# A change to a kernel

A Trainium2 kernel in raw Bass. Each change is traced through the code before it is run; then its result is given, and at the end why.

## The kernel

This version passes the check below. Parts that the changes do not touch are left out, as marked.

~~~python
import concourse.bass as bass
from concourse import mybir
from contextlib import ExitStack
def xattn_ffn(nc: bass.Bass, x, ctx_in, sel_w, sel_mu, imp_center, imp_slope, lora_up, lora_dn,
              bias_w, debias_w, out):
    f32, f16 = mybir.dt.float32, mybir.dt.float16
    ALU = mybir.AluOpType
    ACT = mybir.ActivationFunctionType
    AX = mybir.AxisListType
    P = 128
    B, S, E = x.shape
    CE = ctx_in.shape[2]
    D = 32
    KV = CE // D
    G = E // D // KV
    ST = S // P
    CB = CE // P
    NX, _, NS = sel_w.shape
    EC = E // P
    UNITS = B * KV
    TILES = B * ST
    EPS = 1e-5
    UP = 16.0
    EXP_SCALE = 1.0 / (UP * UP * D ** 0.5)
    SHIFT_UNIT = 4096.0
    NP3 = 3 * D
    STACK = NP3 + 1
    NE = NX * NS
    WC = 2 * NE + NX
# ... lines 30 to 33 left out
    o_scr = nc.dram_tensor("x_attended", [B, S, G, KV, D], f32, kind="Internal").ap()
    def wait(eng, sem, count):
        if not isinstance(count, int) or count > 0:
            eng.wait_ge(sem, count)
    with ExitStack() as keep:
        sem = lambda name: keep.enter_context(nc.semaphore(name))
        ident = keep.enter_context(nc.sbuf_tensor("ident", [P, P], f32))
        ones = keep.enter_context(nc.sbuf_tensor("ones", [P, P], f32))
        power = keep.enter_context(nc.sbuf_tensor("power", [P, 1], f32))
        consts_set, ident_set = sem("consts_set"), sem("ident_set")
# ... lines 44 to 51 stand in the diff
        def load_unit(sp, u):
            b, h, slot = u // KV, u % KV, u % SLOTS
            c, rows = h * D // P, slice(h * D % P, h * D % P + D)
            high = k_scr[b, 0, c, rows]
            sp.dma_start(q_high[:, slot], q_scr[b, 0, h]).then_inc(m_in[slot], 16)
            sp.dma_start(k_high[:, slot], high.unsqueeze(0).to_broadcast([G, D, S])).then_inc(m_in[slot], 16)
# ... lines 58 to 60 left out
            for row, part in enumerate((0, 1, 0)):
                sp.dma_start(k_stack[row * D:(row + 1) * D, slot], k_scr[b, part, c, rows]).then_inc(s_in[slot], 16)
        GROUPS, EARLY = 4, 2
        xa_early = [keep.enter_context(nc.sbuf_tensor(f"xa{i}", [P, ST, E], f32)) for i in range(EARLY)]
        t_in = [sem(f"t_in{i}") for i in range(GROUPS * ST)]
        a_tiles = o_scr.rearrange("b (t p) g h d -> (b t) p (g h d)", p=P)
        kb = lambda name, shape: keep.enter_context(nc.sbuf_tensor(name, shape, f32))
        sel_sb = kb("sel_sb", [P, NX, EC, NS])
        upd_sb = kb("upd_sb", [P, NX, EC, NS])
# ... lines 70 to 73 left out
        w_all = kb("w_all", [P, EC, WC])
        down = kb("down", [P, E])
        mix = kb("mix", [P, ST, P])
        prod_mem = kb("prod_mem", [P, 2 * KV * P])
# ... lines 78 to 85 left out
        with ExitStack() as own:
            sb = lambda name, shape, dt: own.enter_context(nc.sbuf_tensor(name, shape, dt))
            BANKS, SUMS = 3, 3
# ... lines 89 to 91 left out
            probs = sb("probs", [P, 2, ST, G, S], f32)
# ... lines 93 to 96 left out
            HALF = KV // 2
# ... lines 98 to 100 left out
            q_parts = prod_mem[:].bitcast(f16).rearrange("p (l h s) -> p l h s", l=2, h=KV)
            k_parts = sb("k_parts", [P, 2, CB, 2 * P], f16)
            stats = sb("stats", [P, 2, 2, 6], f32)
            mv = sb("mv", [P, 2, 2], f32)
# ... lines 105 to 113 stand in the diff
            xo_in, o_scaled = [sem("xo_in0"), sem("xo_in1")], sem("o_scaled")
            max_scored, reduced, max_turned = sem("max_scored"), sem("reduced"), sem("max_turned")
            shift_made, scored, exped, pv_done = sem("shift_made"), sem("scored"), sem("exped"), sem("pv_done")
            front_done, back_done, den_done = sem("front_done"), sem("back_done"), sem("den_done")
            x_in = [sem("x_in0"), sem("x_in1")]
            stats_done, mv_done, var_ready = sem("stats_done"), sem("mv_done"), sem("var_ready")
            rstd_done, xn_done = sem("rstd_done"), sem("xn_done")
            centred = sem("centred")
# ... lines 122 to 127 stand in the diff
            LEAD = ST + ST // 2
            live = lambda u: 0 <= u < UNITS
            maxima_at = lambda u, t: ((u * ST + t + LEAD) // ST, (t + LEAD) % ST)
            FIRST, PIECES = ST + 1, 3
# ... lines 132 to 146 left out
            bank_of, bank_before, free_at, last_in = {}, {}, [0] * BANKS, [None] * BANKS
            for i, use in enumerate(filled):
                bank = min(range(BANKS), key=lambda b: free_at[b])
                if use[0] == "part" and use[1] >= FIRST and use[2] > 0:
                    bank = bank_of["part", use[1], use[2] - 1]
                bank_of[use] = bank
# ... lines 153 to 158 stand in the diff
                pool.memset(ones[:], 1.0).then_inc(consts_set, 1)
                pool.memset(power[:], -0.5).then_inc(consts_set, 1)
                pool.wait_ge(ident_set, 1)
                pool.affine_select(out=ident[:], in_=ident[:], compare_op=ALU.not_equal, fill=1.0,
                                   base=0, pattern=[[-1, P]], channel_multiplier=1
                                   ).then_inc(consts_set, 1)
                def inverse_root(n):
                    k = n % 2
                    wait(pool, var_ready, n + 1)
                    wait(pool, xn_done, n - 1)
                    pool.tensor_tensor(rstd[:, k:k + 1], var_eps[:, k:k + 1], power[:], ALU.pow
                                       ).then_inc(rstd_done, 1)
# ... lines 171 to 182 left out
                pool.wait_ge(zeroed, 4 + NX)
                for n in range(2, FIRST + 1):
                    inverse_root(n)
                def normalise(u):
                    half, h = u // HALF % 2, u % HALF
                    wait(pool, inv_made, u + 1)
                    wait(pool, o_taken, u + 1)
                    turned_rows = o_t[:, u % 2].rearrange("p (a d) -> p a d", d=D)
                    pool.tensor_tensor(turned_rows, turned_rows,
                                       inv[:, u % 2].unsqueeze(2).to_broadcast([P, S // D, D]),
                                       ALU.mult).then_inc(o_scaled, 1)
                    wait(pool, xo_in[half], 16 * G * HALF * (u // KV + 1))
# ... lines 195 to 201 stand in the diff
                        pool.tensor_tensor(sums[:, (2 * u - 1) % SUMS], probs[:, (u - 1) % 2, 2],
                                           probs[:, (u - 1) % 2, 3], ALU.add).then_inc(back_done, 1)
                    if live(u - 2):
# ... lines 205 to 215 stand in the diff
                    b, t = n // ST, n % ST
                    wait(sp, centred, n - 1)
                    wait(sp, turned, PIECES * (n - 2) + 1)
                    sp.dma_start(xin[:, n % 2, :], x[b, t * P:(t + 1) * P, :]).then_inc(x_in[n % 2], 16)
                    sp.dma_start(cin[:, n % 2, :], ctx_in[b, t * P:(t + 1) * P, :]).then_inc(x_in[n % 2], 16)
                def store_split(n):
                    b, cols = n // ST, slice((n - 1) % ST * P, (n % ST + 1) * P)
                    wait(sp, low_done, PIECES * (n + 1))
                    sp.dma_start(q_scr[b, :, :, :, cols].rearrange("l h p s -> p (l h) s"),
                                 q_parts[:].rearrange("p l h s -> p (l h) s")).then_inc(split_out, 16)
                    sp.dma_start(k_scr[b, :, :, :, cols].rearrange("l h p s -> p (l h) s"),
                                 k_parts[:].rearrange("p l h s -> p (l h) s")).then_inc(split_out, 16)
# ... lines 228 to 235 left out
                def store_half(u):
                    b, half = u // KV, u // HALF % 2
                    wait(sp, o_made, u + 1)
                    for g in range(G):
                        sp.dma_start(o_scr[b, :, g, half * HALF:(half + 1) * HALF, :]
                                     .rearrange("(a c) h d -> c a (h d)", c=D),
                                     o_all[g * D:(g + 1) * D, half].rearrange("c a h d -> c a (h d)")
                                     ).then_inc(a_out[half], 16)
                def load_addend(j, g):
                    b, half = j // 2, j % 2
# ... lines 246 to 255 left out
                sp.dma_start(mu_sb[:], sel_mu.rearrange("n (p c) -> p n c", c=EC)).then_inc(w_in, 16)
                sp.dma_start(deb_sb[:], debias_w.rearrange("n (p c) -> p n c", c=EC)).then_inc(w_in, 16)
# ... lines 258 to 262 left out
                sp.wait_ge(split_out, 64)
                for u in range(SLOTS):
                    load_unit(sp, u)
                sp.wait_ge(zeroed, 3)
# ... lines 267 to 273 stand in the diff
                        if (u + 3) % KV == 0:
                            sp.wait_ge(split_out, 64 * ((u + 3) // KV + 1))
                        load_unit(sp, u + 3)
                    if u % 2 == 0 and (n - 1) % 2 == 1 and FIRST <= n - 1 < TILES:
# ... lines 278 to 288 left out
                    if u == UNITS - KV:
                        sp.wait_ge(prep, 5)
                        for half in range(2):
                            sp.wait_ge(a_out[half], 64 * EARLY)
                        sp.wait_ge(low_done, PIECES * TILES)
                    if UNITS - KV <= u < UNITS:
# ... lines 295 to 302 stand in the diff
                    if t == 0:
                        wait(pe, m_in[u % SLOTS], 16 * 2 * (u // SLOTS + 1))
                    wait(pe, reduced, ST * u + t)
                    for g in range(G):
                        rows = slice(g * D, (g + 1) * D)
                        last = pe.matmul(s_ps[:, g, :], q_high[rows, u % SLOTS, t * P:(t + 1) * P],
                                         k_high[rows, u % SLOTS, :], start=True, stop=True)
                    last.then_inc(max_scored, 1)
# ... lines 311 to 320 left out
                def turn_part(n, i):
# ... lines 322 to 327 left out
                    for c in range(CB if i == 0 else KV // 2):
                        src = cin[:, n % 2] if i == 0 else xn[:, n % 2, (i - 1) * E // 2:i * E // 2]
                        last = pe.transpose(bank[:, c * P:(c + 1) * P], src[:, c * P:(c + 1) * P], ident[:])
# ... lines 331 to 351 left out
                def denominators(u):
                    wait(pe, front_done, u + 1)
                    wait(pe, back_done, u + 1)
                    bank_free("den", u, 0)
                    wait(pe, den_taken, u)
                    for part in range(2):
                        for g in range(G):
                            last = pe.matmul(st_ps[g * D:(g + 1) * D, bank_of["den", u, 0], :], ones[:, 0:D],
                                             sums[:, (2 * u + part) % SUMS, g, :], start=(part == 0), stop=(part == 1))
                    last.then_inc(den_done, 1)
# ... lines 362 to 365 left out
                def turn_down(half):
                    pe.wait_ge(prep, 1)
                    wait(pe, down_copied, half)
                    for i in range(4):
                        last = pe.transpose(o_ps[0:NE, i * P:(i + 1) * P], deg_cols[:, 4 * half + i, :], ident[:])
# ... lines 371 to 382 left out
                for u in range(-AHEAD, UNITS + 2):
                    for t in range(ST):
# ... lines 385 to 392 left out
                        if live(u):
                            score_keys(u, t, 0)
                        if t == 0:
                            if live(u - 1):
# ... lines 397 to 408 stand in the diff
                    act.wait_ge(down_turned, half + 1)
                    act.activation(down[0:NE, :].rearrange("m (p c) -> m c p", c=EC)[:, 4 * half:4 * half + 4, :],
                                   o_ps[0:NE].rearrange("m (c p) -> m c p", p=P), ACT.Copy
                                   ).then_inc(down_copied, 1)
                def copy_constants():
                    act.wait_ge(folded, 1)
                    act.activation(cst[:], o_ps[:, 0:WC + 2 * NX], ACT.Copy).then_inc(cst_done, 1)
                    act.wait_ge(cst_done, 1)
                    act.activation(neg_slope[:], cst[:, WC + NX:], ACT.Copy, scale=-1.0).then_inc(cst_done, 1)
                def make_shift(u):
                    wait(act, max_turned, u + 1)
                    wait(act, shift_in[u % 2], 16 * (u // 2))
                    act.activation(shift[:, u % 2, :], st_ps[0:G * ST, bank_of["max", u, 0], 0:P], ACT.Copy,
                                   scale=-1.0 / SHIFT_UNIT).then_inc(shift_made, 1)
                def centre(n):
                    wait(act, var_ready, n + 1)
                    wait(act, turned, PIECES * (n - 1))
                    act.activation(xn[:, n % 2], xin[:, n % 2, :], ACT.Identity, scale=1.0,
                                   bias=neg_mean[:, n % 2:n % 2 + 1]).then_inc(centred, 1)
# ... lines 428 to 446 left out
                for n in range(FIRST):
                    centre(n)
                    scale_centred(n)
# ... lines 450 to 455 stand in the diff
                        if u % 2 == 0 and whole(tile):
                            scale_centred(tile)
                        if u % 2 == 1 and whole(tile + 1):
                            centre(tile + 1)
                    for t in range(ST):
# ... lines 461 to 468 left out
                        if live(u):
                            s = u % 2
                            wait(act, pv_done, ST * (u - 2) + t + 1)
                            wait(act, front_done if t < ST // 2 else back_done, u - 1)
                            for g in range(G):
# ... lines 474 to 477 left out
                                    centring_pass()
                                wait(act, scored, NSC * u + n + 1)
                                act.activation(probs[:, s, t, g, :], st_ps[:, bank_of["score", u, n], :], ACT.Exp,
# ... lines 481 to 486 stand in the diff
                    dve.wait_ge(w_in, 80)
                    dve.wait_ge(zeroed, 4 + NX)
                    for n, w in enumerate((sel_sb, upd_sb)):
# ... lines 490 to 493 left out
                    dve.tensor_scalar(w_all[:, :, 2 * NE:], mu_sb[:].rearrange("p n c -> p c n"), -2.0, None,
                                      ALU.mult).then_inc(prep, 1)
# ... lines 496 to 514 left out
                def take_denominators(u):
                    wait(dve, den_done, u + 1)
                    wait(dve, inv_made, u)
                    dve.transpose(den_t[:], st_ps[:, bank_of["den", u, 0], :]).then_inc(den_taken, 1)
                def invert(u):
                    wait(dve, den_taken, u + 1)
                    wait(dve, o_made, u - 1)
                    dve.reciprocal(inv[:, u % 2, :], den_t[:, 0:S:D]).then_inc(inv_made, 1)
                def moments(n):
                    first_moments(n)
                    last_moments(n)
# ... lines 526 to 558 left out
                statistics(0)
                for n in range(FIRST):
                    statistics(n + 1)
# ... lines 562 to 568 stand in the diff
                        if live(maxima_at(u, t)[0]):
                            largest(*maxima_at(u, t))
                        if late and t < PIECES:
# ... lines 572 to 577 left out
                            first_moments(n + 1)
                        if early and t == 2:
                            last_moments(n + 1)
# ... lines 581 to 780 stand in the diff
                    wait(dve, z_done, n + 2)
                    dve.tensor_tensor(z_sb[:, 2 * pair:2 * pair + 2, :], z_ps[:, :, 0:WC],
                                      cst[:, 0:WC].unsqueeze(1).to_broadcast([P, 2, WC]), ALU.subtract
                                      ).then_inc(z_read, 1)
# ... lines 785 to 787 left out
                def linker(q, done):
                    count = [done]
                    def link(ins):
                        count[0] += 1
                        ins.then_inc(gate_chain, 1)
                        dve.wait_ge(gate_chain, GATE * q + count[0])
                    return link, count
                def scores(q, k):
# ... lines 796 to 805 stand in the diff
                    link(dve.reciprocal(row(3), row(1)))
                    link(dve.tensor_tensor(row(4), row(2), row(3), ALU.mult))
                    link(dve.tensor_tensor(row(5), row(4), over(cst[:, WC:WC + NX]), ALU.subtract))
                    link(dve.tensor_tensor(row(6), row(5), over(neg_slope[:]), ALU.mult))
                    dve.tensor_scalar_min(row(7), row(6), 87.0).then_inc(e_ready, 1)
                    assert count[0] == ARGS, count
                def gates(q, k):
                    link, count = linker(q, ARGS)
                    dve.wait_ge(e_done, q + 1)
                    link(dve.tensor_scalar_add(row(8), z_e[:], 1.0))
                    link(dve.reciprocal(row(9), row(8)))
                    link(dve.reduce_max(top[:, 0, :], row(9), AX.X))
                    link(dve.tensor_tensor(row(10), row(9), each(top[:, 0, :]), ALU.is_ge))
                    link(dve.tensor_tensor(row(11), row(10), over(rank[:]), ALU.mult))
# ... lines 820 to 826 stand in the diff
                    dve.tensor_scalar_add(x_scale[:, k, :], x_scale[:, k, :], 1.0)
                    dve.tensor_tensor(mix[:, :, 0:NE].rearrange("p t (n s) -> p t n s", n=NX),
                                      z_sb[:, :, NE:2 * NE].rearrange("p t (n s) -> p t n s", n=NX),
                                      mix[:, :, NE:NE + NX].unsqueeze(3).to_broadcast([P, ST, NX, NS]),
                                      ALU.mult).then_inc(mix_done, 1)
# ... lines 832 to 837 stand in the diff
                    for g in range(G):
                        last = dve.scalar_tensor_tensor(out=by_head(x_out[:, t, :], g),
                                                        in0=xa[k][:, t, g * KV * D:(g + 1) * KV * D]
                                                        .rearrange("p (h d) -> p h d", d=D),
                                                        scalar=x_scale[:, k, t:t + 1], in1=by_head(r_ps[:], g),
                                                        op0=ALU.mult, op1=ALU.add)
                    last.then_inc(final, 1)
# ... lines 845 to 867 stand in the diff
                    if before:
                        finish(q - 1, last, 2)
                    if more:
                        gates(q, k)
                    if before:
                        finish(q - 1, last, 3)
# ... lines 874 to 892 left out
~~~

## The check

Each version is built for the chip and then run in the instruction-level simulator with its race detector on. The run must end, and the outputs must be finite and agree with the reference within bounds. A version can fail by a data race, a semaphore race, a deadlock, NaN or inf, wrong values, a read of memory that it has not written, or a refusal by the build. The simulator fills memory that was never written with NaN and refuses most reads of bytes that still belong to an earlier tile.

## Change 1, to the kernel above

~~~diff
--- before.py
+++ after.py
@@ -44,8 +44,9 @@
         SLOTS = 4
         q_stack = keep.enter_context(nc.sbuf_tensor("q_stack", [STACK, SLOTS, G, S], f16))
         k_stack = keep.enter_context(nc.sbuf_tensor("k_stack", [STACK, SLOTS, S], f16))
-        q_high = keep.enter_context(nc.sbuf_tensor("q_high", [P, SLOTS, S], f16))
-        k_high = keep.enter_context(nc.sbuf_tensor("k_high", [P, SLOTS, S], f16))
+        high_mem = keep.enter_context(nc.sbuf_tensor("high_mem", [P, SLOTS * S], f32))
+        highs = high_mem[:].bitcast(f16).rearrange("p (k l s) -> p k l s", k=2, l=SLOTS)
+        q_high, k_high = highs[:, 0], highs[:, 1]
         s_in = [sem(f"s_in{i}") for i in range(SLOTS)]
         m_in = [sem(f"m_in{i}") for i in range(SLOTS)]
         rows_set = sem("rows_set")
@@ -105,9 +106,30 @@
             var_eps = sb("var_eps", [P, 2], f32)
             rstd = sb("rstd", [P, 2], f32)
             neg_mean = sb("neg_mean1", [P, 2], f32)
-            s_ps = own.enter_context(nc.psum_tensor("s_ps", [P, G, S], f32))
-            st_ps = own.enter_context(nc.psum_tensor("st_ps", [P, BANKS, S], f32))
-            o_ps = own.enter_context(nc.psum_tensor("o_ps", [P, S], f32))
+            psum = own.enter_context(nc.psum_tensor("psum", [P, 8, S], f32))
+            s_ps, st_ps, o_ps = psum[:, 0:G], psum[:, G:G + BANKS], psum[:, G + BANKS]
+            tail_mem = probs[:].rearrange("p s t g c -> p s (t g c)")
+            as_tiles = lambda v: v.rearrange("p (t e) -> p t e", e=E)
+            xa = xa_early + [as_tiles(tail_mem[:, s, 0:ST * E]) for s in range(2)]
+            x_out = as_tiles(tail_mem[:, 1, ST * E:2 * ST * E])
+            mixT = tail_mem[:, 0, ST * E:ST * E + ST * P].rearrange("p (t m) -> p t m", t=ST)
+            y = as_tiles(prod_mem[:])
+            yT = high_mem[:].rearrange("p (t c m) -> p t c m", t=2, m=P)
+            stats3 = sb("stats3", [P, 2, 2, 6], f32)
+            mv3 = sb("mv3", [P, GROUPS, ST, 2], f32)
+            var_eps3 = sb("var_eps3", [P, ST], f32)
+            neg_mean3 = sb("neg_mean", [P, ST], f32)
+            rstd3 = sb("rstd3", [P, GROUPS, ST], f32)
+            neg_mr = sb("neg_mr", [P, GROUPS, ST], f32)
+            z_sb = sb("z_sb", [P, ST, WC], f32)
+            sq = sel_sb[:].rearrange("p n c s -> p (n c s)")[:, 0:ST * NE].rearrange("p (t m) -> p t m", t=ST)
+            rows = upd_sb[:].rearrange("p n c s -> p (n c s)")[:, 0:12 * ST * NX].rearrange(
+                "p (j t n) -> p j t n", j=12, t=ST)
+            y_sq = sb("y_sq", [P, 2, ST], f32)
+            top = sb("top", [P, 2, ST], f32)
+            z_e = sb("z_e", [P, ST, NX], f32)
+            x_scale = sb("x_scale", [P, GROUPS, ST], f32)
+            skip_part = sb("skip_part", [P, ST], f32)
             shift_in = [sem("shift_in0"), sem("shift_in1")]
             v_sem = [sem("v_in0"), sem("v_in1")]
             a_out = [sem("a_out0"), sem("a_out1")]
@@ -122,6 +144,12 @@
             turned, high_done, low_done = sem("turned"), sem("high_done"), sem("low_done")
             split_out = sem("split_out")
             o_taken, den_taken, inv_made, o_made = sem("o_taken"), sem("den_taken"), sem("inv_made"), sem("o_made")
+            t_out = [sem(f"t_out{i}") for i in range(ST)]
+            ln_chain, gate_chain = sem("ln_chain"), sem("gate_chain")
+            var_ready3, rstd_done3, y_done = sem("var_ready3"), sem("rstd_done3"), sem("y_done")
+            y_turned, yT_done, z_done = sem("y_turned"), sem("yT_done"), sem("z_done")
+            z_read, e_ready, e_done, mix_done = sem("z_read"), sem("e_ready"), sem("e_done"), sem("mix_done")
+            mix_turned, mixT_done, r_done, final = sem("mix_turned"), sem("mixT_done"), sem("r_done"), sem("final")
             block = own.enter_context(nc.Block())
             NSC = ST * G
             AHEAD = 2
@@ -153,6 +181,15 @@
                 if last_in[bank] is not None:
                     bank_before[use] = last_in[bank]
                 free_at[bank], last_in[bank] = max(i, free_at[bank]) + KEPT[use[0]] + 1, use
+            spare = [i for i in range(BANKS) if i != bank_of["den", UNITS - 1, 0]]
+            y_ps = s_ps.rearrange("p (t c) s -> p t (c s)", t=2).rearrange("p t (c m) -> p t c m", m=P)
+            z_ps = st_ps[:, spare[0]].rearrange("p (t w) -> p t w", t=2)
+            mix_ps = st_ps[:, 1 - spare[0]].rearrange("p (t m) -> p t m", t=ST)
+            r_ps = psum[:, G + BANKS - 1:].rearrange("p a s -> p (a s)")
+            def steps(eng, body):
+                for q in range(B + 1):
+                    body(q, q % GROUPS, q < B, q > 0)
+            o_tiles = out.rearrange("b (t p) e -> (b t) p e", p=P)
             @block.gpsimd
             def _(pool):
                 pool.memset(ident[:], 0.0).then_inc(ident_set, 1)
@@ -195,7 +232,17 @@
                     wait(pool, o_scaled, u + 1)
                     pool.tensor_tensor(o_all[:, half, :, h, :], o_all[:, half, :, h, :], turned_rows,
                                        ALU.add).then_inc(o_made, 1)
+                def row_root(q, k, t):
+                    n = ST * q + t
+                    wait(pool, var_ready3, n + 1)
+                    pool.tensor_tensor(rstd3[:, k, t:t + 1], var_eps3[:, t:t + 1], power[:],
+                                       ALU.pow).then_inc(rstd_done3, 1)
+                    wait(pool, rstd_done3, 2 * n + 1)
+                    pool.tensor_tensor(neg_mr[:, k, t:t + 1], rstd3[:, k, t:t + 1],
+                                       neg_mean3[:, t:t + 1], ALU.mult).then_inc(rstd_done3, 1)
                 for u in range(-AHEAD, UNITS + 2):
+                    if u == UNITS + 1:
+                        row_root(1, 1, 0)
                     if live(u - 1):
                         wait(pool, exped, NSC * u)
                         wait(pool, den_done, u - 1)
@@ -205,11 +252,16 @@
                         normalise(u - 2)
                     if u % 2 == 1 and whole(tile_of(u) + 1):
                         inverse_root(tile_of(u) + 1)
+                    if u == UNITS - 1:
+                        for t in range(ST):
+                            row_root(0, 0, t)
                     if live(u):
                         wait(pool, exped, NSC * u + NSC // 2)
                         wait(pool, den_done, u - 1)
                         pool.tensor_tensor(sums[:, 2 * u % SUMS], probs[:, u % 2, 0], probs[:, u % 2, 1],
                                            ALU.add).then_inc(front_done, 1)
+                for n in range(ST + 1, TILES):
+                    row_root(n // ST, n // ST % GROUPS, n % ST)
             @block.sync
             def _(sp):
                 def load_x(n):
@@ -267,7 +319,7 @@
                 sp.dma_start(down[NE:NE + NX, :], bias_w).then_inc(b_in, 16)
                 sp.dma_start(c_part[0:1, WC:WC + NX], imp_center.rearrange("(o n) -> o n", o=1)).then_inc(b_in, 16)
                 sp.dma_start(c_part[0:1, WC + NX:], imp_slope.rearrange("(o n) -> o n", o=1)).then_inc(b_in, 16)
-                for u in range(-AHEAD, UNITS + 3):
+                for u in range(-AHEAD, UNITS + 2):
                     n = tile_of(u)
                     if SLOTS <= u + 3 < UNITS:
                         wait(sp, scored, NSC * u)
@@ -295,8 +347,33 @@
                         n = u - (UNITS - KV)
                         sp.dma_start(xa_early[n // ST][:, n % ST, :], a_tiles[n]).then_inc(t_in[n], 16)
                 sp.wait_ge(b_in, 48)
-                for half in range(2):
-                    sp.wait_ge(a_out[half], 64 * B)
+                def load(q, k, t):
+                    n = ST * q + t
+                    wait(sp, final, n - GROUPS * ST + 1)
+                    for half in range(2):
+                        sp.wait_ge(a_out[half], 64 * (q + 1))
+                    sp.dma_start(xa[k][:, t, :], a_tiles[n]).then_inc(t_in[ST * k + t], 16)
+                def store(q, t):
+                    n = ST * q + t
+                    sp.wait_ge(final, n + 1)
+                    sp.dma_start(o_tiles[n],
+                                 x_out[:, t, :]).then_inc(t_out[t], 16)
+                def body(q, k, more, before):
+                    for t in range(ST):
+                        if before:
+                            store(q - 1, t)
+                        if EARLY < q + GROUPS - 1 < B:
+                            load(q + GROUPS - 1, (k + GROUPS - 1) % GROUPS, t)
+                for u in (UNITS - 2, UNITS - 1):
+                    sp.wait_ge(pv_done, ST * (u + 1))
+                    sp.wait_ge(back_done, u + 1)
+                    if u == UNITS - 2:
+                        for t in range(ST):
+                            load(EARLY, EARLY, t)
+                store_half(UNITS - 1)
+                steps(sp, body)
+                for t in range(ST):
+                    sp.wait_ge(t_out[t], 16 * B)
             @block.tensor
             def _(pe):
                 def score_rows(u, t):
@@ -397,12 +474,81 @@
                                 gather(u - 1, ST - 1)
                         elif live(u):
                             gather(u, t - 1)
-                        if t == ST - 1 and live(u - 1):
+                        if t == ST - 1 and live(u - 1) and live(u):
                             denominators(u - 1)
                         if t == 2 and live(u + 1):
                             turn_max(u + 1)
                         if live(u):
                             score_keys(u, t, 1)
+                def turn(q, t):
+                    n = ST * q + t
+                    if n == 0:
+                        pe.wait_ge(reduced, ST * UNITS)
+                    wait(pe, y_done, n + 1)
+                    wait(pe, yT_done, n - 1)
+                    for c in range(EC):
+                        last = pe.transpose(y_ps[:, t % 2, c, :], y[:, t % 2, c:E:EC], ident[:])
+                    last.then_inc(y_turned, 1)
+                def project(q, t):
+                    n = ST * q + t
+                    if n == 0:
+                        pe.wait_ge(exped, NSC * UNITS)
+                    wait(pe, yT_done, n + 1)
+                    if t % 2 == 0:
+                        wait(pe, z_read, ST // 2 * q + t // 2)
+                    for c in range(EC):
+                        last = pe.matmul(z_ps[:, t % 2, 0:WC], yT[:, t % 2, c, :], w_all[:, c, :],
+                                         start=(c == 0), stop=(c == EC - 1))
+                    last.then_inc(z_done, 1)
+                def turn_mix(q):
+                    if q == 0:
+                        pe.wait_ge(den_taken, UNITS)
+                        pe.wait_ge(o_taken, UNITS)
+                    wait(pe, mix_done, q + 1)
+                    wait(pe, mixT_done, q)
+                    for t in range(ST):
+                        last = pe.transpose(mix_ps[:, t, :], mix[:, t, :], ident[:])
+                    last.then_inc(mix_turned, 1)
+                def result(q, t):
+                    n = ST * q + t
+                    wait(pe, mixT_done, q + 1)
+                    wait(pe, final, n)
+                    for half in range(2):
+                        last = pe.matmul(r_ps[:, half * 512:(half + 1) * 512], mixT[:, t, :],
+                                         down[:, half * 512:(half + 1) * 512], start=True, stop=True)
+                    last.then_inc(r_done, 1)
+                def body(q, k, more, before):
+                    following = more and not (isinstance(q, int) and q == B - 1)
+                    if not before:
+                        turn(q, 0)
+                        turn(q, 1)
+                        project(q, 0)
+                        turn(q, 2)
+                        project(q, 1)
+                        denominators(UNITS - 1)
+                    if before:
+                        turn_mix(q - 1)
+                        result(q - 1, 0)
+                    if more:
+                        turn(q, 3)
+                        project(q, 2)
+                    if before:
+                        result(q - 1, 1)
+                    if following:
+                        turn(q + 1, 0)
+                    if more:
+                        project(q, 3)
+                    if before:
+                        result(q - 1, 2)
+                    if following:
+                        turn(q + 1, 1)
+                        project(q + 1, 0)
+                    if before:
+                        result(q - 1, 3)
+                    if following:
+                        turn(q + 1, 2)
+                        project(q + 1, 1)
+                steps(pe, body)
             @block.scalar
             def _(act):
                 def copy_down(half):
@@ -450,6 +596,15 @@
                     for i in range(PIECES):
                         high_part(n, i)
                 centre(FIRST)
+                def normalise(q, k, t):
+                    n = ST * q + t
+                    if n == 0:
+                        act.wait_ge(split_out, 64 * B)
+                    wait(act, rstd_done3, 2 * n + 2)
+                    wait(act, y_turned, n - 1)
+                    act.activation(y[:, t % 2, :].rearrange("p (h g d) -> p h g d", h=KV, g=G),
+                                   xa[k][:, t, :].rearrange("p (g h d) -> p h g d", h=KV, g=G),
+                                   ACT.Identity, scale=rstd3[:, k, t:t + 1], bias=neg_mr[:, k, t:t + 1]).then_inc(y_done, 1)
                 for u in range(-AHEAD, UNITS):
                     tile = tile_of(u)
                     def centring_pass():
@@ -481,6 +636,47 @@
                                                scale=EXP_SCALE).then_inc(exped, 1)
                         elif t == 2 and live(u + 1):
                             make_shift(u + 1)
+                        if u == UNITS - 1 and t == 2:
+                            normalise(0, 0, 0)
+                def copy_yT(q, t):
+                    n = ST * q + t
+                    if n == 0:
+                        act.wait_ge(max_scored, ST * UNITS)
+                    wait(act, y_turned, n + 1)
+                    wait(act, z_done, n - 1)
+                    act.activation(yT[:, t % 2], y_ps[:, t % 2], ACT.Copy).then_inc(yT_done, 1)
+                def body(q, k, more, before):
+                    following = more and not (isinstance(q, int) and q == B - 1)
+                    after = (k + 1) % GROUPS
+                    if not before:
+                        normalise(q, k, 1)
+                        copy_yT(q, 0)
+                        normalise(q, k, 2)
+                        copy_yT(q, 1)
+                        normalise(q, k, 3)
+                        copy_yT(q, 2)
+                    if before:
+                        if q == 1:
+                            act.wait_ge(pv_done, ST * UNITS)
+                            act.wait_ge(back_done, UNITS)
+                        wait(act, mix_turned, q)
+                        act.activation(mixT[:], mix_ps[:], ACT.Copy).then_inc(mixT_done, 1)
+                    if following:
+                        normalise(q + 1, after, 0)
+                    if more:
+                        copy_yT(q, 3)
+                    if following:
+                        normalise(q + 1, after, 1)
+                        copy_yT(q + 1, 0)
+                        normalise(q + 1, after, 2)
+                    if more:
+                        wait(act, e_ready, q + 1)
+                        act.activation(z_e[:], rows[:, 7], ACT.Exp).then_inc(e_done, 1)
+                    if following:
+                        copy_yT(q + 1, 1)
+                        normalise(q + 1, after, 3)
+                        copy_yT(q + 1, 2)
+                steps(act, body)
             @block.vector
             def _(dve):
                 def ffn_weights():
@@ -562,7 +758,20 @@
                     for i in range(PIECES):
                         low_part(n, i)
                 ffn_weights()
-                for u in range(-AHEAD, UNITS + 2):
+                LN = 2
+                ARGS, GATE = 7, 15
+                def row_moments(q, k, t):
+                    n, s = ST * q + t, t % 2
+                    wait(dve, t_in[ST * k + t], 16 * (q // GROUPS + 1))
+                    dve.bn_stats(stats3[:, s, 0, :], xa[k][:, t, 0:512])
+                    dve.bn_stats(stats3[:, s, 1, :], xa[k][:, t, 512:1024]).then_inc(ln_chain, 1)
+                    dve.wait_ge(ln_chain, LN * n + 1)
+                    dve.bn_aggr(mv3[:, k, t, :], stats3[:, s]).then_inc(ln_chain, 1)
+                    dve.wait_ge(ln_chain, LN * n + 2)
+                    wait(dve, rstd_done3, 2 * (n - ST) + 2)
+                    dve.tensor_scalar(neg_mean3[:, t:t + 1], mv3[:, k, t, 0:1], -1.0, None, ALU.mult)
+                    dve.tensor_scalar_add(var_eps3[:, t:t + 1], mv3[:, k, t, 1:2], EPS).then_inc(var_ready3, 1)
+                for u in range(-AHEAD, UNITS + 1):
                     n = tile_of(u)
                     early, late = u % 2 == 0 and whole(n + 1), u % 2 == 1 and whole(n)
                     for t in range(ST):
@@ -581,200 +790,10 @@
                         if early and t == 3:
                             variance(n + 1)
                             guard(n + 1)
-                        if t == ST - 1 and live(u - 1):
+                        if t == ST - 1 and live(u - 1) and live(u):
                             take_denominators(u - 1)
-        with ExitStack() as own:
-            sb = lambda name, shape, dt: own.enter_context(nc.sbuf_tensor(name, shape, dt))
-            xa = xa_early + [sb(f"xa{i}", [P, ST, E], f32) for i in range(EARLY, GROUPS)]
-            y = sb("y", [P, 2, E], f32)
-            yT = sb("yT", [P, 2, EC, P], f32)
-            x_out = sb("x_out", [P, ST, E], f32)
-            mixT = sb("mixT", [P, ST, P], f32)
-            stats = sb("stats3", [P, 2, 2, 6], f32)
-            mv = sb("mv3", [P, GROUPS, ST, 2], f32)
-            var_eps = sb("var_eps3", [P, 2], f32)
-            neg_mean = sb("neg_mean", [P, 2], f32)
-            rstd = sb("rstd3", [P, GROUPS, ST], f32)
-            neg_mr = sb("neg_mr", [P, GROUPS, ST], f32)
-            z_sb = sb("z_sb", [P, ST, WC], f32)
-            sq = sb("sq", [P, ST, NE], f32)
-            rows = sb("rows", [P, 12, ST, NX], f32)
-            y_sq = sb("y_sq", [P, 2, ST], f32)
-            top = sb("top", [P, 2, ST], f32)
-            z_e = sb("z_e", [P, ST, NX], f32)
-            x_scale = sb("x_scale", [P, GROUPS, ST], f32)
-            skip_part = sb("skip_part", [P, ST], f32)
-            y_ps = own.enter_context(nc.psum_tensor("y_ps", [P, 2, EC, P], f32))
-            z_ps = own.enter_context(nc.psum_tensor("z_ps", [P, 2, 256], f32))
-            mix_ps = own.enter_context(nc.psum_tensor("mix_ps", [P, ST, P], f32))
-            r_ps = own.enter_context(nc.psum_tensor("r_ps", [P, E], f32))
-            t_out = [sem(f"t_out{i}") for i in range(ST)]
-            ln_chain, gate_chain = sem("ln_chain"), sem("gate_chain")
-            var_ready, rstd_done, y_done = sem("var_ready3"), sem("rstd_done3"), sem("y_done")
-            y_turned, yT_done, z_done = sem("y_turned"), sem("yT_done"), sem("z_done")
-            z_read, e_ready, e_done, mix_done = sem("z_read"), sem("e_ready"), sem("e_done"), sem("mix_done")
-            mix_turned, mixT_done, r_done, final = sem("mix_turned"), sem("mixT_done"), sem("r_done"), sem("final")
-            block = own.enter_context(nc.Block())
-            def steps(eng, body):
-                for q in range(B + 1):
-                    body(q, q % GROUPS, q < B, q > 0)
-            o_tiles = out.rearrange("b (t p) e -> (b t) p e", p=P)
-            @block.sync
-            def _(sp):
-                def load(q, k, t):
-                    n = ST * q + t
-                    wait(sp, final, n - GROUPS * ST + 1)
-                    sp.dma_start(xa[k][:, t, :], a_tiles[n]).then_inc(t_in[ST * k + t], 16)
-                def store(q, t):
-                    n = ST * q + t
-                    sp.wait_ge(final, n + 1)
-                    sp.dma_start(o_tiles[n],
-                                 x_out[:, t, :]).then_inc(t_out[t], 16)
-                def body(q, k, more, before):
-                    for t in range(ST):
-                        if before:
-                            store(q - 1, t)
-                        if EARLY < q + GROUPS - 1 < B:
-                            load(q + GROUPS - 1, (k + GROUPS - 1) % GROUPS, t)
-                for t in range(ST):
-                    load(EARLY, EARLY, t)
-                steps(sp, body)
-                for t in range(ST):
-                    sp.wait_ge(t_out[t], 16 * B)
-            @block.gpsimd
-            def _(pool):
-                def inverse_root(q, k, t):
-                    n = ST * q + t
-                    wait(pool, var_ready, n + 1)
-                    pool.tensor_tensor(rstd[:, k, t:t + 1], var_eps[:, t % 2:t % 2 + 1], power[:],
-                                       ALU.pow).then_inc(rstd_done, 1)
-                    wait(pool, rstd_done, 2 * n + 1)
-                    pool.tensor_tensor(neg_mr[:, k, t:t + 1], rstd[:, k, t:t + 1],
-                                       neg_mean[:, t % 2:t % 2 + 1], ALU.mult).then_inc(rstd_done, 1)
-                for n in range(TILES):
-                    inverse_root(n // ST, n // ST % GROUPS, n % ST)
-            @block.tensor
-            def _(pe):
-                def turn(q, t):
-                    n = ST * q + t
-                    wait(pe, y_done, n + 1)
-                    wait(pe, yT_done, n - 1)
-                    for c in range(EC):
-                        last = pe.transpose(y_ps[:, t % 2, c, :], y[:, t % 2, c:E:EC], ident[:])
-                    last.then_inc(y_turned, 1)
-                def project(q, t):
-                    n = ST * q + t
-                    wait(pe, yT_done, n + 1)
-                    if t % 2 == 0:
-                        wait(pe, z_read, ST // 2 * q + t // 2)
-                    for c in range(EC):
-                        last = pe.matmul(z_ps[:, t % 2, 0:WC], yT[:, t % 2, c, :], w_all[:, c, :],
-                                         start=(c == 0), stop=(c == EC - 1))
-                    last.then_inc(z_done, 1)
-                def turn_mix(q):
-                    wait(pe, mix_done, q + 1)
-                    wait(pe, mixT_done, q)
-                    for t in range(ST):
-                        last = pe.transpose(mix_ps[:, t, :], mix[:, t, :], ident[:])
-                    last.then_inc(mix_turned, 1)
-                def result(q, t):
-                    n = ST * q + t
-                    wait(pe, mixT_done, q + 1)
-                    wait(pe, final, n)
-                    for half in range(2):
-                        last = pe.matmul(r_ps[:, half * 512:(half + 1) * 512], mixT[:, t, :],
-                                         down[:, half * 512:(half + 1) * 512], start=True, stop=True)
-                    last.then_inc(r_done, 1)
-                def body(q, k, more, before):
-                    following = more and not (isinstance(q, int) and q == B - 1)
-                    if not before:
-                        turn(q, 0)
-                        turn(q, 1)
-                        project(q, 0)
-                        turn(q, 2)
-                        project(q, 1)
-                    if before:
-                        turn_mix(q - 1)
-                        result(q - 1, 0)
-                    if more:
-                        turn(q, 3)
-                        project(q, 2)
-                    if before:
-                        result(q - 1, 1)
-                    if following:
-                        turn(q + 1, 0)
-                    if more:
-                        project(q, 3)
-                    if before:
-                        result(q - 1, 2)
-                    if following:
-                        turn(q + 1, 1)
-                        project(q + 1, 0)
-                    if before:
-                        result(q - 1, 3)
-                    if following:
-                        turn(q + 1, 2)
-                        project(q + 1, 1)
-                steps(pe, body)
-            @block.scalar
-            def _(act):
-                def normalise(q, k, t):
-                    n = ST * q + t
-                    wait(act, rstd_done, 2 * n + 2)
-                    wait(act, y_turned, n - 1)
-                    act.activation(y[:, t % 2, :].rearrange("p (h g d) -> p h g d", h=KV, g=G),
-                                   xa[k][:, t, :].rearrange("p (g h d) -> p h g d", h=KV, g=G),
-                                   ACT.Identity, scale=rstd[:, k, t:t + 1], bias=neg_mr[:, k, t:t + 1]).then_inc(y_done, 1)
-                def copy_yT(q, t):
-                    n = ST * q + t
-                    wait(act, y_turned, n + 1)
-                    wait(act, z_done, n - 1)
-                    act.activation(yT[:, t % 2], y_ps[:, t % 2], ACT.Copy).then_inc(yT_done, 1)
-                def body(q, k, more, before):
-                    following = more and not (isinstance(q, int) and q == B - 1)
-                    after = (k + 1) % GROUPS
-                    if not before:
-                        normalise(q, k, 0)
-                        normalise(q, k, 1)
-                        copy_yT(q, 0)
-                        normalise(q, k, 2)
-                        copy_yT(q, 1)
-                        normalise(q, k, 3)
-                        copy_yT(q, 2)
-                    if before:
-                        wait(act, mix_turned, q)
-                        act.activation(mixT[:], mix_ps[:], ACT.Copy).then_inc(mixT_done, 1)
-                    if following:
-                        normalise(q + 1, after, 0)
-                    if more:
-                        copy_yT(q, 3)
-                    if following:
-                        normalise(q + 1, after, 1)
-                        copy_yT(q + 1, 0)
-                        normalise(q + 1, after, 2)
-                    if more:
-                        wait(act, e_ready, q + 1)
-                        act.activation(z_e[:], rows[:, 7], ACT.Exp).then_inc(e_done, 1)
-                    if following:
-                        copy_yT(q + 1, 1)
-                        normalise(q + 1, after, 3)
-                        copy_yT(q + 1, 2)
-                steps(act, body)
-            @block.vector
-            def _(dve):
-                LN = 2
-                ARGS, GATE = 7, 15
-                def moments(q, k, t):
-                    n, s = ST * q + t, t % 2
-                    wait(dve, t_in[ST * k + t], 16 * (q // GROUPS + 1))
-                    dve.bn_stats(stats[:, s, 0, :], xa[k][:, t, 0:512])
-                    dve.bn_stats(stats[:, s, 1, :], xa[k][:, t, 512:1024]).then_inc(ln_chain, 1)
-                    dve.wait_ge(ln_chain, LN * n + 1)
-                    dve.bn_aggr(mv[:, k, t, :], stats[:, s]).then_inc(ln_chain, 1)
-                    dve.wait_ge(ln_chain, LN * n + 2)
-                    wait(dve, rstd_done, 2 * n - 2)
-                    dve.tensor_scalar(neg_mean[:, s:s + 1], mv[:, k, t, 0:1], -1.0, None, ALU.mult)
-                    dve.tensor_scalar_add(var_eps[:, s:s + 1], mv[:, k, t, 1:2], EPS).then_inc(var_ready, 1)
+                        if u * ST + t in range(ST * UNITS - 6, ST * UNITS - 2):
+                            row_moments(0, 0, u * ST + t - (ST * UNITS - 6))
                 def read_z(q, pair):
                     n = ST * q + 2 * pair
                     wait(dve, mix_done, q)
@@ -796,10 +815,10 @@
                     link, count = linker(q, 0)
                     dve.wait_ge(z_read, ST // 2 * (q + 1))
                     dve.tensor_tensor(sq[:], z_sb[:, :, 0:NE], z_sb[:, :, 0:NE], ALU.mult)
-                    dve.wait_ge(rstd_done, 2 * ST * (q + 1))
-                    link(dve.tensor_tensor(y_sq[:, 0, :], mv[:, k, :, 1], rstd[:, k, :], ALU.mult))
+                    dve.wait_ge(rstd_done3, 2 * ST * (q + 1))
+                    link(dve.tensor_tensor(y_sq[:, 0, :], mv3[:, k, :, 1], rstd3[:, k, :], ALU.mult))
                     link(dve.scalar_tensor_tensor(out=y_sq[:, 1, :], in0=y_sq[:, 0, :], scalar=float(E),
-                                                  in1=rstd[:, k, :], op0=ALU.mult, op1=ALU.mult))
+                                                  in1=rstd3[:, k, :], op0=ALU.mult, op1=ALU.mult))
                     link(dve.tensor_tensor(row(1), z_sb[:, :, 2 * NE:], each(y_sq[:, 1, :]), ALU.add))
                     dve.reduce_sum(row(2).rearrange("p t n -> p (t n)"),
                                    sq[:].rearrange("p t (n s) -> p (t n) s", n=NX), AX.X)
@@ -820,7 +839,7 @@
                     dve.tensor_scalar(skip_part[:], top[:, 0, :], -1.0, 1.0, ALU.mult, ALU.add)
                     link(dve.reduce_max(top[:, 1, :], row(11), AX.X))
                     link(dve.tensor_tensor(row(0), row(11), each(top[:, 1, :]), ALU.is_equal))
-                    dve.tensor_tensor(x_scale[:, k, :], skip_part[:], rstd[:, k, :], ALU.mult)
+                    dve.tensor_tensor(x_scale[:, k, :], skip_part[:], rstd3[:, k, :], ALU.mult)
                     wait(dve, mix_turned, q)
                     link(dve.tensor_tensor(mix[:, :, NE:NE + NX], row(0), each(top[:, 0, :]), ALU.mult))
                     dve.tensor_tensor(mix[:, :, ONE_ROW], skip_part[:], neg_mr[:, k, :], ALU.mult)
@@ -832,6 +851,9 @@
                     assert count[0] == GATE, count
                 def finish(q, k, t):
                     n = ST * q + t
+                    if n == 0:
+                        dve.wait_ge(pv_done, ST * UNITS)
+                        dve.wait_ge(back_done, UNITS)
                     wait(dve, r_done, n + 1)
                     wait(dve, t_out[t], 16 * q)
                     by_head = lambda v, g: v.rearrange("p (h g d) -> p g h d", h=KV, g=G)[:, g]
@@ -845,23 +867,24 @@
                 def body(q, k, more, before):
                     following = more and not (isinstance(q, int) and q == B - 1)
                     after, last = (k + 1) % GROUPS, (k - 1) % GROUPS
-                    if not before:
-                        for t in range(ST):
-                            moments(q, k, t)
                     if following:
-                        moments(q + 1, after, 0)
+                        row_moments(q + 1, after, 0)
                     if more:
                         read_z(q, 0)
+                    if not before:
+                        take_denominators(UNITS - 1)
                     if following:
-                        moments(q + 1, after, 1)
+                        row_moments(q + 1, after, 1)
+                    if not before:
+                        invert(UNITS - 1)
                     if before:
                         finish(q - 1, last, 0)
                     if following:
-                        moments(q + 1, after, 2)
+                        row_moments(q + 1, after, 2)
                     if before:
                         finish(q - 1, last, 1)
                     if following:
-                        moments(q + 1, after, 3)
+                        row_moments(q + 1, after, 3)
                     if more:
                         read_z(q, 1)
                         scores(q, k)
~~~

### Trace

1. Hunks in order.
 - q_high and k_high become f16 halves of one f32 `high_mem`.
 - PSUM becomes one `psum` tensor; the tail's xa[2..3], x_out and mixT alias `probs`, y aliases `prod_mem`, yT aliases `high_mem`, sq and rows alias `sel_sb`/`upd_sb`; small tail tensors are added.
 - Tail semaphores are declared beside the first block's, some renamed with a 3.
 - `spare`, y_ps, z_ps, mix_ps, r_ps, `steps` and o_tiles are made.
 - Pool gains `row_root`; SP loses one loop trip and gains the tail; PE, ACT and DVE gain their tails; `denominators(UNITS-1)`, its take and its invert move.
 - The second block, and so the barrier between blocks, goes.

2. Shapes. bn_stats on 0:512 and 512:1024 gives E=1024. Eight 2 KiB banks with G+BANKS+1=8 give S=512, G=4, ST=4, KV=8. high_mem is 2048 f32, or 4096 f16 = 2*4*512; yT is 2*8*128 = 2048. prod_mem is 2*8*128 = 2048 = y's 2*1024. Each `probs` slot is 8192 floats: xa[2+s] takes t=0,1 of slot s, x_out t=2,3 of slot 1, mixT the start of t=2 of slot 0. sq needs 4*NE of 8*NE. rows needs 48*NX of 8*NX*NS, which fits for NS of 6 or more; NS is not printed. The extra SBUF is a few KiB (z_sb mostly), and the total cannot be formed.

3. Does the tail overwrite `probs` while it is read? SP waits `pv_done` >= ST*(UNITS-1) and `back_done` >= UNITS-1 before `load(EARLY,...)` into slot 0, whose last unit is UNITS-2. Pool issues the front sum of a unit before its back sum, and the Trainium skill's PSUM page calls the GpSimd queue strict FIFO; that alone speaks of queue order, yet each core does its own share in order, and back_done fires when all have finished. The next pair of waits, ST*UNITS and UNITS, precedes xa[3]. `finish` at n==0 waits the same for x_out, and ACT at q==1 for mixT. Closed.

4. y over q_parts: `act.wait_ge(split_out, 64 * B)`. store_split covers two tiles with two DMAs, 32 per pair, 64 per batch, so the value is the final one and both DMAs have read everything. yT over q_high/k_high: copy_yT(0,0) waits `max_scored` ST*UNITS, the last score_rows matmul; PE itself had waited m_in. Closed.

5. y_ps uses banks 0-3. `pe.wait_ge(reduced, ST * UNITS)` follows the last DVE read of s_ps. The spare banks: den bank 0 gives z=1, mix=0; den 1 gives z=0, mix=1; den 2 gives z=0, mix=1. r_ps is banks 6 and 7, that is st bank 2 and o_ps. So z never meets den(UNITS-1), and turn_mix waits den_taken UNITS and o_taken UNITS before mix or r is written. project(0,0) waits exped NSC*UNITS, which covers scores.

6. Could z's bank still hold den(UNITS-2), taken by DVE at u=UNITS-1, t=3? PE waits no den_taken for den(UNITS-2) before project(0,0). After that den two score banks are filled, then den(UNITS-1). With similar KEPT values the scores take the other two banks and den(UNITS-1) returns to the same bank, which is excluded from z. KEPT is left out, so only a small doubt remains.

7. Does the moved denominator work deadlock? PE: turn 0, turn 1, project 0, turn 2, project 1, denominators. ACT did normalise(0,0,0) at u=UNITS-1, t=2. It needs rstd_done3 2, from Pool's row_root before front(UNITS-1). That needs var_ready3 from DVE trips 4*UNITS-6 to 4*UNITS-3, which are t=2,3 of UNITS-2 and t=0,1 of UNITS-1. Pool's front of UNITS-1 needs exped only for t<2, already issued by ACT. No loop forms.

8. DVE body(0): row_moments(1,1,0), read_z(0,0) needing z_done 2, take_denominators, row_moments(1,1,1) needing rstd_done3 4, invert. Pool at UNITS+1 does row_root(1,1,0) needing var_ready3 5, already given, then normalise(UNITS-1) needing inv_made UNITS. PE's denominators need back_done UNITS, made at Pool trip UNITS. No cycle. Later row_roots start at ST+1=5, so n=4 is done once and rstd_done3 stays in order.

9. neg_mean3 and var_eps3 now have four columns. The wait `2 * (n - ST) + 2` is the finish of row_root n-4: n=4 gives 2, n=8 gives 10. That matches.

10. SP: `load(2,...)` waits a_out 64*3 before `store_half(UNITS-1)`. With B=3 this would wait on itself; with B of 4 or more the third batch was stored earlier. B is not printed; GROUPS=4 and the rule `EARLY < q + GROUPS - 1 < B` suggest more than three. load(3) comes after store_half, so B=4 works. The loop loses trip UNITS+2, and store_half(UNITS-1) is written out.

11. What did the block barrier cover? cst and neg_slope: ACT wrote them early, and read_z waits z_done, which comes through yT_done from ACT later in its queue. down rows NE onward and c_part share b_in; the constants' fold must have c_part, and one semaphore for three DMAs only tells at 48. That wait lies in left-out PE lines; PE's result runs later on the same queue. ident, rank and mix come through `zeroed` and consts waits. sel_sb/upd_sb: ffn_weights reads them on DVE, any PE reads precede project in its queue, and `scores` follows z_read.

12. Legality: Pool touches only SBUF; matmuls write within one bank each (512 columns, or WC within half a bank); z_ps's halves share a bank as before, each accumulated in turn with start at c==0, and the earlier half is already complete. Names: row_moments, row_root and the renamed semaphores agree in every printed use.

13. No certain fault was met. The riskiest access is project(0,0) into the spare bank, closed for scores by `pe.wait_ge(exped, NSC * UNITS)` and for den by the choice of `spare`. Remaining doubts are KEPT, B, and the SBUF total. The forecast is a pass; a race is the next likeliest.

Verdict before the run: it passes the check (chance of passing: 66 in 100).

### Result

The version passed the check. It also gave the right result on a Trainium2 chip.

## Why change 1 passed

A near version deadlocked:

~~~text
DeadlockException: Deadlock detected!
simulate(): machine quiescent with 52 timeline(s) still parked — deadlock:
  core 0 I-12884: parked on SemWait { wait: SyncWait { sync_type: semaphore, id: 177, ant_name: Some("rstd_done3"), wait_mode: sem_ge_imm, wait_value: Some(18), wait_reg: None }, receive_overhead_ns: 4 }
  core 0 I-14810: parked on SemWait { wait: SyncWait { sync_type: semaphore, id: 119, ant_name: Some("t_in8"), wait_mode: sem_ge_imm, wait_value: Some(16), wait_reg: None }, receive_overhead_ns: 7 }
[cut]
~~~

From that version to this one:

~~~diff
--- before.py
+++ after.py
@@ -348,4 +348,31 @@
                         sp.dma_start(xa_early[n // ST][:, n % ST, :], a_tiles[n]).then_inc(t_in[n], 16)
                 sp.wait_ge(b_in, 48)
+                def load(q, k, t):
+                    n = ST * q + t
+                    wait(sp, final, n - GROUPS * ST + 1)
+                    for half in range(2):
+                        sp.wait_ge(a_out[half], 64 * (q + 1))
+                    sp.dma_start(xa[k][:, t, :], a_tiles[n]).then_inc(t_in[ST * k + t], 16)
+                def store(q, t):
+                    n = ST * q + t
+                    sp.wait_ge(final, n + 1)
+                    sp.dma_start(o_tiles[n],
+                                 x_out[:, t, :]).then_inc(t_out[t], 16)
+                def body(q, k, more, before):
+                    for t in range(ST):
+                        if before:
+                            store(q - 1, t)
+                        if EARLY < q + GROUPS - 1 < B:
+                            load(q + GROUPS - 1, (k + GROUPS - 1) % GROUPS, t)
+                for u in (UNITS - 2, UNITS - 1):
+                    sp.wait_ge(pv_done, ST * (u + 1))
+                    sp.wait_ge(back_done, u + 1)
+                    if u == UNITS - 2:
+                        for t in range(ST):
+                            load(EARLY, EARLY, t)
+                store_half(UNITS - 1)
+                steps(sp, body)
+                for t in range(ST):
+                    sp.wait_ge(t_out[t], 16 * B)
             @block.tensor
             def _(pe):
~~~

The easiest break is on the SP queue. xa[2] and xa[3] now alias `probs`, so their loads must wait for the last attention units, yet they must exist and must not sit behind something that waits for them. `load(EARLY, EARLY, t)` runs after `sp.wait_ge(pv_done, ST * (u + 1))` and `sp.wait_ge(back_done, u + 1)` with u = UNITS - 2: the last readers of slot 0. It also waits `a_out` at 64 * 3, which earlier batches supply if B is at least 4. `store_half(UNITS - 1)` follows, then `steps(sp, body)`, which loads group 3 and stores the outputs.

The near version lacks exactly these SP lines. Its message fits: a wait on `t_in8` at 16 is `t_in[ST * k + t]` with k = 2, t = 0, in `row_moments(2, 2, 0)`, so likely I-14810 on DVE. `rstd_done3` at 18 is 2 * 8 + 2, `normalise(2, 2, 0)`, likely I-12884 on ACT. Without the load, no increment reaches `t_in8`; tile 8 gets no moments, hence no root and no normalising. The rule, from code and message: a wait needs an increment that some queue issues.

No chip run of the near version is shown.

The trace in hindsight. Step 10 decided it: it followed `load(2,...)`, `store_half(UNITS-1)` and load(3) in SP order, with `a_out` at 64 * 3, though it did not ask where `t_in8` gets its increment. Steps 3, 7, 8 and 9 recount correctly: trips 4*UNITS-6 to 4*UNITS-3, waits 2 and 10 for n = 4 and 8. Step 6 rested on `KEPT`, left out, and step 11 on unseen PE waits for `b_in`; step 13's "for den by the choice of `spare`" covers den(UNITS-1), while den(UNITS-2) stays as step 6 left it. The result settles that B is not 3, that the SBUF total fits, and that the simulator met no race in the z bank; the unseen lines remain unread.

To carry over. When a second block is merged into the first, check that each load and store of the removed block still stands on its queue, and that the waits it gained for aliased memory come from work issued before it.
